# A change to a kernel

A Trainium2 kernel in raw Bass. Each change is traced through the code before it is run; then its result is given, and at the end why.

## The inputs

From the reference program:

~~~python
kernel_name = 'mk_xattn_ffn_d2_seqx_r8_3e7f0e'
~~~

The reference program's inputs, by name, type and shape:

~~~text
x: float32 [16, 128, 256]
ctx_2048: float32 [16, 128, 256]
L0_xattn_ssm_kernel: float32 [16, 256]
L0_xattn_D: float32 [16]
L0_ffn_gate_weight: float32 [16, 256]
L0_ffn_e_score_correction_bias: float32 [16]
L0_ffn_gate_w: float32 [16, 128, 256]
L0_ffn_up_w: float32 [16, 128, 256]
L0_ffn_down_w: float32 [16, 256, 128]
L0_ffn_sh_gate_w: float32 [256, 256]
L0_ffn_sh_up_w: float32 [256, 256]
L0_ffn_sh_down_w: float32 [256, 256]
L1_ffn_Wg: float32 [8, 256]
L1_ffn_W1: float32 [896, 256]
L1_ffn_W2: float32 [256, 896]
L1_ffn_W3: float32 [896, 256]
L1_ffn_A1: float32 [8, 32, 256]
L1_ffn_B1: float32 [8, 896, 32]
L1_ffn_A2: float32 [8, 32, 896]
L1_ffn_B2: float32 [8, 256, 32]
L1_ffn_A3: float32 [8, 32, 256]
L1_ffn_B3: float32 [8, 896, 32]
~~~

## The kernel

This version passes the check below. Parts that the changes do not touch are left out, as marked.

~~~python
import concourse.bass as bass
from concourse import mybir
from contextlib import ExitStack
FP32 = mybir.dt.float32
F32R = mybir.dt.float32r
BF16 = mybir.dt.bfloat16
FP16 = mybir.dt.float16
INT32 = mybir.dt.int32
ALU = mybir.AluOpType
ACT = mybir.ActivationFunctionType
AX = mybir.AxisListType
P = 128
BATCH = 16
SEQ = 128
DIM = 256
TOKENS = BATCH * SEQ
TILES = TOKENS // P
HALVES = DIM // P
EPS = 1e-5
HEADS = 16
HEAD_DIM = 8
CHUNK_B = 8
CHUNKS = BATCH // CHUNK_B
PAIRS = CHUNK_B * HEAD_DIM * HEAD_DIM
KPAD = 3 * P
GROUP_T = 512
TOKEN_GROUPS = TOKENS // GROUP_T
EXPERTS = 16
GROUPS = 4
TOP_GROUPS = 2
TOP_EXPERTS = 4
ROUTED_SCALE = 2.5
SHARED_BLOCKS = 2
FBLOCKS = EXPERTS + SHARED_BLOCKS
MOE_COLS = 3 * DIM
SHARED_STEPS = TOKEN_GROUPS * SHARED_BLOCKS
LAG = 2
W_ORDER = [EXPERTS + n for n in range(SHARED_BLOCKS)] + list(range(EXPERTS))
SPLIT_EARLY = HEADS // 2
STAGES, LATE_STAGES = 4, 2
BIG = 1e30
SENTINELS = 8 - TOP_EXPERTS
ROUTED_PAIRS = (TOKENS * TOP_EXPERTS // P + EXPERTS) // 2
# ... lines 44 to 51 stand in the diff
CTX_SLOTS = 3
LORA_EXPERTS = 8
RANK = 32
PICKS = 2
LORA_BLOCKS = 7
LORA_CHUNKS = LORA_BLOCKS + 1
LORA_COLS = 6 * DIM
def build(nc, a, out):
    x_rows = a["x"].rearrange("(t p) d -> p t d", p=P)
    out_rows = out.rearrange("(t p) d -> p t d", p=P)
    kpad_dram = nc.dram_tensor("kpad_scratch", [HEADS, KPAD], FP32).ap()
    y_dram = nc.dram_tensor("y_scratch", [TOKENS, ROW], FP32).ap()
    slots_dram = nc.dram_tensor("slots_scratch", [ROUTED_TILES * P, DIM], FP32).ap()
    with ExitStack() as whole:
        banks = [whole.enter_context(nc.psum_tensor(f"bank{i}", [P, 512], FP32)) for i in range(8)]
        def far(name, shape, dt=F32R):
            return whole.enter_context(nc.sbuf_tensor(name, shape, dt, side="right"))
        with ExitStack() as residual:
            def keep(name, shape, dt=FP32):
                return residual.enter_context(nc.sbuf_tensor(name, shape, dt))
            ident = keep("ident", [P, P])
            norm = (keep("stats", [P, TILES, 6]), keep("meanvar", [P, TILES, 2]), keep("rstd", [P, TILES]),
                    keep("minus_half", [P, TILES]))
            x_sb = keep("x_sb", [P, TILES, DIM])
            bias_sb, comb_idx = keep("bias_sb", [P, EXPERTS]), keep("comb_idx", [P, TILES, TOP_EXPERTS], INT32)
# ... lines 77 to 94 left out
def conv_phase(nc, memory, a, x_rows, kpad_dram, ident, x_sb, norm, q_t, w_hi, w_lo, banks):
    stats, meanvar, rstd, minus_half = norm
    def sb(name, shape, dt=FP32):
        return memory.enter_context(nc.sbuf_tensor(name, shape, dt))
# ... lines 99 to 107 left out
    TOEPLITZ_PARTS = ((0, 2), (2, HEADS // 2), (HEADS // 2, HEADS))
    with ExitStack() as s:
        def sem(name):
            return s.enter_context(nc.semaphore(name))
        kpad_zero, k_loaded, d_added, kpad_stored = map(sem, ("kpad_zero", "k_loaded", "d_added", "kpad_stored"))
        toeplitz_loaded = [sem(f"toeplitz_loaded{i}") for i in range(len(TOEPLITZ_PARTS))]
        x_loaded = [sem(f"x_loaded{i}") for i in range(QUARTERS)]
        ctx_loaded, ident_done = map(sem, ("ctx_loaded", "ident_done"))
        stats_done, mv_done, rstd_step = map(sem, ("stats_done", "mv_done", "rstd_step"))
        y_ready, q_transposed, q_copied = map(sem, ("y_ready", "q_transposed", "q_copied"))
        kv_ready, conv_done, prod_ready, reduced = map(sem, ("kv_ready", "conv_done", "prod_ready", "reduced"))
        hi_split, lo_split = sem("hi_split"), sem("lo_split")
        staged = [sem(f"staged{i}") for i in range(STAGES)]
# ... lines 121 to 124 left out
        def _(sp):
            for i in range(QUARTERS):
                sp.dma_start(x_sb[:, 4 * i:4 * i + 4, :], x_rows[:, 4 * i:4 * i + 4, :]).then_inc(x_loaded[i], 16)
            def load_toeplitz(part):
                first, end = TOEPLITZ_PARTS[part]
                sp.dma_start(toeplitz[:, first:end, :], bass.AP(kpad_dram.tensor, first * KPAD, [
                    [1, P], [KPAD, end - first], [1, 2 * P]])).then_inc(toeplitz_loaded[part], 16)
# ... lines 132 to 137 left out
            for k, n in enumerate(W_ORDER[:SPLIT_EARLY]):
# ... lines 139 to 142 left out
        def _(pool):
# ... lines 144 to 149 left out
            for i in range(QUARTERS):
                tiles = slice(4 * i, 4 * i + 4)
# ... lines 152 to 158 left out
            for h in range(HEADS):
# ... lines 160 to 164 left out
                for c in range(CHUNKS):
                    pool.wait_ge(conv_done, CHUNKS * h + c + 1)
                    for m in range(HALVES):
                        feat = ctx_t[:, m, :].rearrange("p (b t) -> p b t", t=SEQ)[
                            :, c * CHUNK_B:(c + 1) * CHUNK_B, bass.ds(h * HEAD_DIM, HEAD_DIM)]
                        last = nc.gpsimd.tensor_tensor(
                            kv[:, c, m, :].rearrange("p (b j i) -> p b j i", j=HEAD_DIM, i=HEAD_DIM),
                            feat.unsqueeze(2).broadcast_to(wide), feat.unsqueeze(3).broadcast_to(wide), ALU.mult)
                    last.then_inc(kv_ready, 1)
        @block.scalar
        def _(act):
# ... lines 176 to 184 left out
            for k, n in enumerate(W_ORDER[:SPLIT_EARLY]):
# ... lines 186 to 188 left out
        def _(pe):
# ... lines 190 to 199 left out
            for h in range(HEADS):
                for part, (first, _) in enumerate(TOEPLITZ_PARTS):
                    if h == first:
# ... lines 203 to 214 left out
        def _(dve):
            dve.wait_ge(k_loaded, 32)
            nc.vector.tensor_tensor(kpad[:, P - 1:P], kpad[:, P - 1:P], d_col[:, :], ALU.add).then_inc(d_added, 1)
            for i in range(QUARTERS + 1):
# ... lines 219 to 226 left out
                if i >= 1:
                    dve.wait_ge(rstd_step, 2 * i)
                    for t in range(4 * i - 4, 4 * i):
                        if t >= 4 and t % 2 == 0:
                            dve.wait_ge(q_transposed, t // 2 - 1)
                        last = nc.vector.tensor_scalar(y[:, t % 4, :], x_sb[:, t, :], meanvar[:, t, 0:1],
                                                       rstd[:, t:t + 1], ALU.subtract, ALU.mult)
# ... lines 234 to 236 left out
            for n in range(HEADS * CHUNKS):
# ... lines 238 to 241 left out
                for m in range(HALVES):
                    if n >= 1:
                        dve.wait_ge(reduced, HALVES * (n - 1) + m + 1)
                    nc.vector.tensor_tensor(
                        prod[:, m, :].rearrange("p (b j i) -> p b j i", j=HEAD_DIM, i=HEAD_DIM),
                        conv_banks[2 * c + m][:, :].rearrange("p (b j i) -> p b j i", j=HEAD_DIM, i=HEAD_DIM),
                        query[m].unsqueeze(2).broadcast_to(wide), ALU.mult).then_inc(prod_ready, 1)
# ... lines 249 to 255 left out
def conv_end_phase(nc, memory, a, y_dram, ident, x_sb, bias_sb, norm, q_t, x_hi, x_lo, banks):
    stats, meanvar, rstd, minus_half = norm
    def sb(name, shape, dt=FP32):
        return memory.enter_context(nc.sbuf_tensor(name, shape, dt))
# ... lines 260 to 264 left out
    with ExitStack() as s:
        def sem(name):
            return s.enter_context(nc.semaphore(name))
        att_turned, x_added, stats_done, mv_done, rstd_step, gate_loaded = map(sem, (
            "att_turned", "x_added", "stats_done", "mv_done", "rstd_step", "gate_loaded"))
        y_ready, turned, xt_copied, hi_done, lo_done, logits_done = map(
            sem, ("y_ready", "turned", "xt_copied", "hi_done", "lo_done", "logits_done"))
        y_stored = sem("y_stored")
# ... lines 273 to 284 left out
        def _(dve):
            for i in range(PAIRS_T + 1):
                if i < PAIRS_T:
                    tiles = slice(2 * i, 2 * i + 2)
# ... lines 289 to 296 left out
                if i >= 1:
                    n = i - 1
                    dve.wait_ge(rstd_step, 2 * n + 2)
                    for t in (2 * n, 2 * n + 1):
                        last = nc.vector.tensor_scalar(y[:, t, :], x_sb[:, t, :], meanvar[:, t, 0:1],
                                                       rstd[:, t:t + 1], ALU.subtract, ALU.mult)
# ... lines 303 to 309 left out
        def _(pool):
            for i in range(PAIRS_T + 2):
                if i < PAIRS_T:
                    tiles = slice(2 * i, 2 * i + 2)
# ... lines 314 to 318 left out
                if i >= 2:
                    n = i - 2
                    pool.wait_ge(hi_done, n + 1)
                    cols = slice(2 * P * n, 2 * P * (n + 1))
# ... lines 323 to 373 left out
def pick_first_max(dve_step, nc, values, shape, order, scratch):
    top, hit, top_hit = scratch
    top_wide, top_hit_wide = top.unsqueeze(2).broadcast_to(shape), top_hit.unsqueeze(2).broadcast_to(shape)
    dve_step(nc.vector.reduce_max(top, values, axis=AX.X))
    dve_step(nc.vector.tensor_tensor(hit, values, top_wide, ALU.is_equal))
    dve_step(nc.vector.tensor_tensor(hit, hit, order, ALU.mult))
    dve_step(nc.vector.reduce_max(top_hit, hit, axis=AX.X))
    dve_step(nc.vector.tensor_tensor(hit, hit, top_hit_wide, ALU.is_equal))
    dve_step(nc.vector.scalar_tensor_tensor(values, hit, -BIG, values, ALU.mult, ALU.add))
# ... lines 383 to 386 left out
    nc.gpsimd.wait_ge(step, 3 * n + 1)
    nc.gpsimd.tensor_tensor(rstd[:, tiles], rstd[:, tiles], minus_half[:, tiles], ALU.pow).then_inc(step, 1)
    nc.gpsimd.wait_ge(step, 3 * n + 2)
    nc.gpsimd.tensor_scalar_mul(rstd[:, tiles], rstd[:, tiles], SOFTMAX_SCALE).then_inc(step, 1)
def moe_phase(nc, memory, a, y_dram, slots_dram, ident, x_sb, bias_sb, comb_idx, x_hi, x_lo, w_hi, w_lo, ctx_ring,
              banks):
    def sb(name, shape, dt=FP32):
        return memory.enter_context(nc.sbuf_tensor(name, shape, dt))
    T, E, G, PER = TILES, EXPERTS, GROUPS, EXPERTS // GROUPS
    N_PICKS, h_cols = T * TOP_EXPERTS, 2 * P
    with nc.sbuf_tensor("lane_hot", [P, N_PICKS, P], FP16) as lane_hot:
        pass
    ht_hi, ht_lo = (sb(n, [P, 2, h_cols], F32R) for n in ("ht_hi", "ht_lo"))
    sl, h = (sb(n, [P, 2, h_cols]) for n in ("routed_silu", "routed_h"))
    y_out = sb("y_out", [P, Y_SLOTS, 2 * DIM])
    tile_hot, reached = sb("tile_hot", [P, N_PICKS, ROUTED_TILES], FP16), sb("reached", [P, ROUTED_TILES, E])
    is_expert = sb("is_expert", [P, ROUTED_TILES, E], BF16)
    scores, weights = sb("scores", [P, T, E]), sb("router_weights", [P, T, E])
    choice, rest = sb("choice", [P, T, E + SENTINELS]), sb("rest", [P, T, E + SENTINELS])
    order, best = sb("order", [P, G]), sb("best", [P, T, 8])
    pair_hi, pair_lo = sb("pair_hi", [P, T * G, 2]), sb("pair_lo", [P, T * G, 2])
    g_top, g_second, g_score, g_hit, g_mask, g_pen = (sb(n, [P, T, G]) for n in (
        "g_top", "g_second", "g_score", "g_hit", "g_mask", "g_pen"))
# ... lines 410 to 416 stand in the diff
    thresholds, upto = sb("thresholds", [P, T]), sb("upto", [P, E, E])
    per_expert = sb("per_expert", [P, E, E])
    tiles_of, tile_end, tile_start = (sb(n, [P, E]) for n in ("tiles_of", "tile_end", "tile_start"))
    tile_nums, tile_expert = sb("tile_nums", [P, ROUTED_TILES]), sb("tile_expert", [P, ROUTED_TILES])
    w_offset, slot_token = sb("w_offset", [P, ROUTED_TILES], INT32), sb("slot_token", [P, ROUTED_TILES], INT32)
    row_w, slot_w = sb("row_w", [P, 2, 2, E]), sb("slot_w", [P, 2, 2])
    rows_in = sb("rows_in", [P, ROW_SLOTS, ROW])
    stage = rows_in[:, :, :].rearrange("p s d -> p (s d)")[:, 0:LATE_STAGES * MOE_COLS].rearrange(
        "p (s c) -> p s c", s=LATE_STAGES)
    late = W_ORDER[SPLIT_EARLY:]
    silu, act = (sb(n, [P, 2, GROUP_T]) for n in ("moe_silu", "moe_act"))
    act_hi, act_lo = (sb(n, [P, 2, GROUP_T], F32R) for n in ("moe_act_hi", "moe_act_lo"))
    xt_hi, xt_lo = act_hi, act_lo
    gate_banks, up_banks, out_banks = banks[0:2], banks[2:4], banks[4:6]
    rank_bank, table_bank = banks[6], banks[7]
    turn_banks, gu_banks, y_banks, ht_bank = banks[0:2], banks[2:4], banks[4:6], banks[6]
    w_flat = [w[:, :, :].rearrange("p n c -> p (n c)") for w in (w_hi, w_lo)]
    with ExitStack() as s:
        def sem(name):
            return s.enter_context(nc.semaphore(name))
        order_done, sigmoid_done, step, picked_ready, weights_ready, weights_stored = map(sem, (
            "order_done", "sigmoid_done", "step", "picked_ready", "weights_ready", "weights_stored"))
        gu_done, silu_done, prod_done, hi_done, lo_done, down_done, x_added = map(sem, (
# ... lines 440 to 447 stand in the diff
        h_turned, ht_high, ht_low, y_copied, ctx_loaded = map(sem, (
            "h_turned", "ht_high", "ht_low", "y_copied", "ctx_loaded"))
        block = s.enter_context(nc.Block())
        def late_splits(m):
            return range(m * len(late) // SHARED_STEPS, (m + 1) * len(late) // SHARED_STEPS)
        STEPS_ROUTED = ROUTED_PAIRS + 4
        def of_pairs(q):
            return SHARED_STEPS + q
        @block.sync
        def _(sp):
            for k, n in enumerate(late):
                if k >= LATE_STAGES:
                    sp.wait_ge(hi_split, 2 * (k - LATE_STAGES) + 1)
                sp.dma_start(stage[:, k % LATE_STAGES, :], a["moe_weights"][n]).then_inc(staged[k % LATE_STAGES], 16)
            sp.wait_ge(weights_ready, 1)
            sp.dma_start(y_dram.rearrange("(t p) d -> p t d", p=P)[:, :, DIM:ROW], weights[:, :, :])\
              .then_inc(weights_stored, 16)
            for b in range(CTX_SLOTS):
                load_ctx(sp, a, ctx_ring, b, ctx_loaded)
            for q in range(ROUTED_PAIRS):
                sp.wait_ge(y_copied, q + 1)
                sp.dma_start(slots_dram.rearrange("(i p) d -> p i d", p=P)[:, 2 * q:2 * q + 2, :],
                             y_out[:, q % Y_SLOTS, :].rearrange("p (k d) -> p k d", k=2))\
# ... lines 471 to 475 left out
        def _(pe):
            def shared_gate_up(m):
# ... lines 478 to 480 left out
                for bank, off in ((gate_banks[m % 2], 0), (up_banks[m % 2], P)):
                    for c in range(HALVES):
                        cols = slice(c * DIM + off, c * DIM + off + P)
                        w = w_hi[:, n, cols], w_lo[:, n, cols]
                        x = x_hi[:, c, token:token + GROUP_T], x_lo[:, c, token:token + GROUP_T]
                        for k, (wp, xp) in enumerate(split_products(w, x)):
                            last = nc.tensor.matmul(bank[:, :], wp, xp, start=(c == 0 and k == 0),
                                                    stop=(c == HALVES - 1 and k == 2))
                last.then_inc(gu_done, 1)
            def shared_down(m):
                n, first, last_one = EXPERTS + m % SHARED_BLOCKS, m % 2 == 0, m % 2 == 1
                pe.wait_ge(lo_done, m + 1)
                if first and m >= 2:
                    pe.wait_ge(x_added, m)
                for t in range(GROUP_T // P):
                    rows = slice(t * P, (t + 1) * P)
                    w = w_hi[:, n, 2 * DIM:3 * DIM], w_lo[:, n, 2 * DIM:3 * DIM]
                    for k, (ap, wp) in enumerate(split_products((act_hi[:, m % 2, rows], act_lo[:, m % 2, rows]), w)):
                        last = nc.tensor.matmul(out_banks[t // 2][:, (t % 2) * DIM:(t % 2 + 1) * DIM], ap, wp,
                                                start=(first and k == 0 and t % 2 == 0),
                                                stop=(last_one and k == 2), skip_group_check=True)
                last.then_inc(down_done, 1)
            def slot_ranks():
                pe.wait_ge(order_done, 4)
                pe.wait_ge(picked_ready, 1)
                nc.tensor.matmul(rank_bank[:, 0:T * E], below[:, :], picked[:, :, :], start=True, stop=False,
                                 skip_group_check=True)
                for t in range(T):
                    last = nc.tensor.matmul(rank_bank[:, (t + 1) * E:(T + 1) * E], ones[:, :],
# ... lines 510 to 517 stand in the diff
                                            start=(n == 0), stop=(n == N_PICKS - 1))
                last.then_inc(table_done, 1)
            for m in range(LAG):
                shared_gate_up(m)
            for m in range(SHARED_STEPS):
                if m + LAG < SHARED_STEPS:
# ... lines 524 to 531 stand in the diff
                    w_offset[0:1, 2 * q:2 * (q + LOAD_PAIRS)], [mybir.EngineType.PE], min_val=0,
                    max_val=(E - 1) * MOE_COLS,
                    skip_runtime_bounds_check_because="VectorE clamps the expert to 0..E-1 before the offset is made")
                for k in range(LOAD_PAIRS):
                    offset[q + k] = values[2 * k:2 * k + 2]
            def turn_rows(q):
                pe.wait_ge(gathered[q % (ROW_SLOTS // 2)], 32 * (2 * q // ROW_SLOTS + 1))
                if q >= 2:
                    pe.wait_ge(xt_low, q - 1)
                else:
                    pe.wait_ge(prod_done, SHARED_STEPS)
                for c in range(HALVES):
                    for k in range(2):
                        last = nc.tensor.transpose(turn_banks[q % 2][:, (2 * c + k) * P:(2 * c + k + 1) * P],
                                                   rows_in[:, (2 * q + k) % ROW_SLOTS, c * P:(c + 1) * P], ident[:, :])
                last.then_inc(turned, 1)
            def gate_up(q):
                if q == 0:
                    pe.wait_ge(lo_split, 16 * len(late))
                pe.wait_ge(xt_low, q + 1)
                if q >= 2:
                    pe.wait_ge(prod_done, of_pairs(q - 1))
                for k in range(2):
                    for c in range(HALVES):
                        rows = slice((2 * c + k) * P, (2 * c + k + 1) * P)
                        w = [v[:, bass.ds(offset[q][k] + c * DIM, DIM)] for v in w_flat]
                        for j, (xp, wp) in enumerate(split_products((xt_hi[:, q % 2, rows], xt_lo[:, q % 2, rows]), w)):
                            last = nc.tensor.matmul(gu_banks[q % 2][:, k * DIM:(k + 1) * DIM], xp, wp,
                                                    start=(c == 0 and j == 0), stop=(c == HALVES - 1 and j == 2))
                last.then_inc(gu_done, 1)
# ... lines 562 to 569 left out
            def down(q):
# ... lines 571 to 575 left out
                for k in range(2):
                    rows = slice(k * P, (k + 1) * P)
                    w = [v[:, bass.ds(offset[q][k] + 2 * DIM, DIM)] for v in w_flat]
                    for j, (hp, wp) in enumerate(split_products((ht_hi[:, q % 2, rows], ht_lo[:, q % 2, rows]), w)):
# ... lines 580 to 583 left out
            pe.wait_ge(offsets_ready, 1)
# ... lines 585 to 597 left out
        def _(act_eng):
            def silu_of(m):
                act_eng.wait_ge(gu_done, m + 1)
# ... lines 601 to 606 left out
            nc.scalar.activation(scores[:, :, :], banks[7][:, 0:T * E].rearrange("p (t e) -> p t e", e=E),
                                 ACT.Sigmoid).then_inc(sigmoid_done, 1)
            silu_of(0)
            for m in range(SHARED_STEPS):
                if m + 1 < SHARED_STEPS:
# ... lines 612 to 623 left out
            def rows_high(q):
                act_eng.wait_ge(turned, q + 1)
                if q >= 2:
                    act_eng.wait_ge(gu_done, of_pairs(q - 1))
                else:
                    act_eng.wait_ge(down_done, SHARED_STEPS)
# ... lines 630 to 635 left out
            def gate_silu(q):
                act_eng.wait_ge(gu_done, of_pairs(q + 1))
# ... lines 638 to 652 left out
        def _(pool):
# ... lines 654 to 665 left out
            for out, base, pattern, partition in (
                    (thresholds, 0, [[P, T]], 0), (expert_ids, 0, [[1, E]], 0), (token_ids, 0, [[P, T]], 1),
                    (tile_nums, 0, [[1, ROUTED_TILES]], 0), (tile_ids, 0, [[1, ROUTED_TILES]], 0),
                    (lanes, 1, [[1, P]], 0)):
# ... lines 670 to 672 left out
            for m in range(SHARED_STEPS):
# ... lines 674 to 682 left out
            pool.wait_ge(table_ready, 1)
            pool.wait_ge(weights_stored, 16)
            pool.wait_ge(hi_split, 2 * len(late))
            for i in range(ROUTED_TILES):
# ... lines 687 to 694 left out
        def _(dve):
# ... lines 696 to 702 left out
            wide_g, wide_e = [P, T, G], [P, T, E]
            def group_scores():
                dve.wait_ge(sigmoid_done, 1)
                dve_step(nc.vector.tensor_tensor(choice[:, :, 0:E], scores[:, :, :],
                                                 bias_sb[:, :].unsqueeze(1).broadcast_to([P, T, E]), ALU.add))
# ... lines 708 to 719 left out
            def pick_group(n):
                hit = pick_first_max(dve_step, nc, g_score[:, :, :], wide_g,
                                     order[:, :].unsqueeze(1).broadcast_to(wide_g),
                                     (top[:, :], g_hit[:, :, :], top_hit[:, :]))
                if n == 0:
                    dve_step(nc.vector.tensor_copy(g_mask[:, :, :], hit))
                else:
                    dve_step(nc.vector.tensor_tensor(g_mask[:, :, :], g_mask[:, :, :], hit, ALU.add))
            def drop_groups():
                dve_step(nc.vector.tensor_scalar(g_pen[:, :, :], g_mask[:, :, :], BIG, -BIG, ALU.mult, ALU.add))
                for per_group, op in ((g_mask, ALU.mult), (g_pen, ALU.add)):
                    for g in range(G):
                        of_group = choice[:, :, g * PER:(g + 1) * PER]
                        last = nc.vector.tensor_tensor(
                            of_group, of_group, per_group[:, :, g:g + 1].broadcast_to([P, T, PER]), op)
                    dve_step(last)
            def best_experts():
                for t in range(T):
                    last = nc.vector.max(best[:, t, :], choice[:, t, :])
                dve_step(last)
            def take_out():
                for t in range(T):
# ... lines 742 to 745 left out
            def expert_weights():
                dve_step(nc.vector.scalar_tensor_tensor(weights[:, :, :], rest[:, :, 0:E], -2 * BIG, scores[:, :, :],
                                                        ALU.is_lt, ALU.mult))
# ... lines 749 to 752 left out
                nc.vector.tensor_tensor(weights[:, :, :], weights[:, :, :],
                                        w_sum[:, :].unsqueeze(2).broadcast_to(wide_e), ALU.mult)\
                  .then_inc(weights_ready, 1)
            def shared_product(m):
                dve.wait_ge(silu_done, m + 1)
                if m >= 2:
                    dve.wait_ge(lo_done, m - 1)
                nc.vector.tensor_tensor(act[:, m % 2, :], silu[:, m % 2, :], up_banks[m % 2][:, :],
                                        ALU.mult).then_inc(prod_done, 1)
            def add_to_x(g):
                dve.wait_ge(down_done, SHARED_BLOCKS * (g + 1))
                for o in range(2):
                    rows = x_sb[:, 4 * g + 2 * o:4 * g + 2 * o + 2, :]
                    nc.vector.tensor_tensor(rows, rows, out_banks[o][:, :].rearrange("p (t d) -> p t d", t=2),
                                            ALU.add).then_inc(x_added, 1)
            def tile_ranges():
                dve.wait_ge(ranks_done, 1)
                counts = rank_bank[:, T * E:(T + 1) * E]
                square = [P, E, E]
                dve_step(nc.vector.tensor_tensor(per_expert[:, :, :], counts.unsqueeze(2).broadcast_to(square),
                                                 thresholds[:, :].unsqueeze(1).broadcast_to(square), ALU.is_gt))
                dve_step(nc.vector.reduce_sum(tiles_of[:, :], per_expert[:, :, :], axis=AX.X))
                dve_step(nc.vector.tensor_tensor(per_expert[:, :, :], upto[:, :, :],
                                                 tiles_of[:, :].unsqueeze(1).broadcast_to(square), ALU.mult))
                dve_step(nc.vector.reduce_sum(tile_end[:, :], per_expert[:, :, :], axis=AX.X))
                dve_step(nc.vector.tensor_tensor(tile_start[:, :], tile_end[:, :], tiles_of[:, :], ALU.subtract))
            def slots():
                ranks = rank_bank[:, 0:T * E].rearrange("p (t e) -> p t e", e=E)
                dve_step(nc.vector.scalar_tensor_tensor(
                    slot[:, :, :], tile_start[:, :].unsqueeze(1).broadcast_to(wide_e), float(P), ranks,
                    ALU.mult, ALU.add))
                dve_step(nc.vector.scalar_tensor_tensor(slot[:, :, :], slot[:, :, :], 1.0, picked[:, :, :],
                                                        ALU.add, ALU.mult))
                for t in range(T):
                    last = nc.vector.max(slot_best[:, t, :], slot[:, t, :])
                dve_step(last)
                dve_step(nc.vector.tensor_scalar(tile_at[:, :, :], slot_best[:, :, :], 1.0 / P,
                                                 -(1.0 / P) - 0.49609375, ALU.mult, ALU.add))
                dve_step(nc.vector.tensor_scalar_add(tile_at[:, :, :], tile_at[:, :, :], ROUNDING))
# ... lines 792 to 820 stand in the diff
                nc.vector.tensor_scalar_mul(w_offset[:, :], tile_expert[:, :], float(MOE_COLS))\
                  .then_inc(offsets_ready, 1)
                nc.vector.tensor_scalar_add(comb_idx[:, :, :], slot_best[:, :, 0:TOP_EXPERTS], -1.0)
                dve_step(nc.vector.tensor_tensor(
# ... lines 825 to 852 stand in the diff
                dve.wait_ge(ht_high, q + 1)
                if q >= 2:
                    dve.wait_ge(down_done, of_pairs(q - 1))
                nc.vector.tensor_tensor(ht_lo[:, q % 2, :], ht_bank[:, (q % 2) * DIM:(q % 2 + 1) * DIM],
                                        ht_hi[:, q % 2, :].bitcast(FP32), ALU.subtract).then_inc(ht_low, 1)
            def weight_products(q):
                dve.wait_ge(gathered[q % (ROW_SLOTS // 2)], 32 * (2 * q // ROW_SLOTS + 1))
                slot0 = 2 * q % ROW_SLOTS
                nc.vector.tensor_tensor(row_w[:, q % 2, :, :], rows_in[:, slot0:slot0 + 2, DIM:ROW],
                                        is_expert[:, 2 * q:2 * q + 2, :], ALU.mult).then_inc(w_mul, 1)
            def slot_weights(q):
                dve.wait_ge(w_mul, q + 1)
                nc.vector.reduce_sum(slot_w[:, q % 2, :], row_w[:, q % 2, :, :], axis=AX.X).then_inc(w_found, 1)
            def rows_low(q):
                dve.wait_ge(hi_done, of_pairs(q + 1))
                if q >= 2:
                    dve.wait_ge(gu_done, of_pairs(q - 1))
                nc.vector.tensor_tensor(xt_lo[:, q % 2, :], turn_banks[q % 2][:, :],
                                        xt_hi[:, q % 2, :].bitcast(FP32), ALU.subtract).then_inc(xt_low, 1)
            def hidden(q):
                dve.wait_ge(silu_done, of_pairs(q + 1))
                dve.wait_ge(w_found, q + 1)
                if q >= 2:
                    dve.wait_ge(h_turned, q - 1)
                for k in range(2):
                    cols = slice(k * P, (k + 1) * P)
                    last = nc.vector.scalar_tensor_tensor(
                        h[:, q % 2, cols], sl[:, q % 2, cols], slot_w[:, q % 2, k:k + 1],
                        gu_banks[q % 2][:, k * DIM + P:(k + 1) * DIM], ALU.mult, ALU.mult)
# ... lines 882 to 898 left out
TG = 2
# ... lines 900 to 904 left out
ROW_TILES = 2
# ... lines 906 to 917 left out
def tail_phase(nc, memory, a, slots_dram, out_rows, ident, x_sb, comb_idx, norm, w_hi, w_lo, ctx_ring, banks):
    stats, meanvar, rstd, minus_half = norm
    def sb(name, shape, dt=FP32):
        return memory.enter_context(nc.sbuf_tensor(name, shape, dt))
    T, E = TILES, LORA_EXPERTS
    stage = sb("lora_stage", [P, STAGE_SLOTS, W_COLS])
    rows_back = sb("rows_back", [P, ROW_TILES, TOP_EXPERTS * DIM])
    y, scaled, z = (sb(n, [P, TG, DIM]) for n in ("att_y", "att_scaled", "lora_y"))
    weights = sb("att_weights", [P, TG, HALVES, DIM])
    minus_top, total, inverse = (sb(n, [P, T, HALVES]) for n in ("att_minus_top", "att_total", "att_inverse"))
    stats2, meanvar2, rstd2 = sb("stats2", [P, T, 6]), sb("meanvar2", [P, T, 2]), sb("rstd2", [P, T])
# ... lines 929 to 945 left out
    with ExitStack() as s:
        def sem(name):
            return s.enter_context(nc.semaphore(name))
        ctx_loaded = [sem(f"ctx_loaded{i}") for i in range(CTX_SLOTS)]
        staged = [sem(f"lora_staged{i}") for i in range(STAGE_SLOTS)]
        gathered = [sem(f"gathered{t}") for t in range(ROW_TILES)]
        hi_split, lo_split, gate_loaded, order_done, ident_cast, stored = map(sem, (
            "lora_hi_split", "lora_lo_split", "gate_loaded", "order_done", "ident_cast", "stored"))
        added, att_stats, att_mv, att_rstd, y_ready, scores_done, top_done, exp_done, inverse_done, scaled_done = map(
            sem, ("added", "att_stats", "att_mv", "att_rstd", "y_ready", "scores_done", "top_done", "exp_done",
                  "inverse_done", "scaled_done"))
        att_done, x_added, stats_done, mv_done, rstd_step, z_ready, turned, xt_copied, x_hi_done, x_low = map(
            sem, ("att_done", "x_added", "stats_done", "mv_done", "rstd_step", "z_ready", "turned", "xt_copied",
                  "x_hi_done", "x_low"))
        logits_done, exp_ready, probs_exp, step, picks_ready, masks_spread, rw_spread, masks_copied, rw_copied = map(
            sem, ("logits_done", "exp_ready", "probs_exp", "step", "picks_ready", "masks_spread", "rw_spread",
                  "masks_copied", "rw_copied"))
        a_done, am_mul, am_hi_done, am_lo_dve, am_lo_pool = map(sem, (
            "a_done", "am_mul", "am_hi_done", "am_lo_dve", "am_lo_pool"))
        first_done, second_done, silu_done, prod_done, weighted, both_done, hi_done, lo_done, down_done = map(sem, (
            "first_done", "second_done", "silu_done", "prod_done", "weighted", "both_done", "hi_done", "lo_done",
            "down_done"))
        terms_done = [sem("second_terms_done"), sem("both_terms_done")]
        t_mul, t_sum, t_hi_done, t_lo_done, out_done, out_added = map(sem, (
# ... lines 970 to 974 left out
        def _(sp):
# ... lines 976 to 992 left out
            for S in range(FIRST_STEP, END_STEP):
# ... lines 994 to 997 left out
                if n == 1 and attention_group(S) is not None:
                    for t in (TG * (g + 1), TG * (g + 1) + 1):
                        if t + CTX_SLOTS < T:
# ... lines 1001 to 1005 left out
        def _(pe):
            def weight_cols(chunk, which, c):
                cols = slice(which * DIM + c * P, which * DIM + (c + 1) * P)
                return w_hi[:, chunk, cols], w_lo[:, chunk, cols]
            def base(F):
# ... lines 1011 to 1017 left out
                for w in range(2):
                    for c in range(HALVES):
                        x = x_hi[:, g % 2, c, :], x_lo[:, g % 2, c, :]
                        for k, (wp, xp) in enumerate(split_products(weight_cols(n, w, c), x)):
                            nc.tensor.matmul(x_banks[F % 2][:, w * GT:(w + 1) * GT], wp, xp,
                                             start=(w == 0 and c == 0 and k == 0), stop=False, skip_group_check=True)
            def low_rank(F, kind):
# ... lines 1025 to 1030 left out
                for w in range(2):
                    for half in range(HALVES):
                        cols = slice(half * GT, (half + 1) * GT)
                        am = am_hi[:, kind, w, cols], am_lo[:, kind, w, cols]
                        for k, (wp, ap) in enumerate(split_products(weight_cols(n, 2 + w, half), am)):
# ... lines 1036 to 1038 left out
            def low_rank_in(g):
# ... lines 1040 to 1043 left out
                for w in range(2):
                    for half in range(HALVES):
                        for c in range(HALVES):
                            cols = slice(w * 2 * DIM + c * DIM + half * P, w * 2 * DIM + c * DIM + (half + 1) * P)
                            w_parts = w_hi[:, FB, cols], w_lo[:, FB, cols]
                            x = x_hi[:, g % 2, c, :], x_lo[:, g % 2, c, :]
                            for k, (wp, xp) in enumerate(split_products(w_parts, x)):
# ... lines 1051 to 1053 left out
            def terms(F, which):
# ... lines 1055 to 1058 left out
                for half in range(HALVES):
                    hid = hid_hi[:, F % 2, which, :], hid_lo[:, F % 2, which, :]
                    for j, (wp, hp) in enumerate(split_products(weight_cols(n, 5, half), hid)):
# ... lines 1062 to 1065 left out
            def down(F):
# ... lines 1067 to 1069 left out
                for t in range(TG):
                    rows = slice(t * P, (t + 1) * P)
                    w = w_hi[:, n, 4 * DIM:5 * DIM], w_lo[:, n, 4 * DIM:5 * DIM]
                    for k, (hp, wp) in enumerate(split_products(
                            (hid_hi[:, F % 2, BOTH, rows], hid_lo[:, F % 2, BOTH, rows]), w)):
# ... lines 1075 to 1078 left out
            def low_rank_out(g):
                pe.wait_ge(t_lo_done, g + 1)
                for t in range(TG):
                    for half in range(HALVES):
                        rows = slice(t * P, (t + 1) * P)
                        cols = slice(4 * DIM + half * DIM, 4 * DIM + (half + 1) * DIM)
                        w = w_hi[:, FB, cols], w_lo[:, FB, cols]
                        for k, (hp, wp) in enumerate(split_products((t_hi[:, half, rows], t_lo[:, half, rows]), w)):
# ... lines 1087 to 1126 left out
            def spread_picks(G):
# ... lines 1128 to 1130 left out
                for kind in range(PICKS):
                    for half in range(HALVES):
                        for k in range(TG):
                            picked = masks[:, k, kind, half * 4:(half + 1) * 4, :].rearrange("p e r -> p (e r)")
                            cols = slice(half * GT + k * P, half * GT + (k + 1) * P)
# ... lines 1136 to 1140 left out
                for pick in range(PICKS):
                    for k in range(TG):
                        last = nc.tensor.matmul(out_banks[G % 2][:, pick * GT + k * P:pick * GT + (k + 1) * P],
                                                rw[:, k, pick:pick + 1].broadcast_to([P, P]), ident[:, :], start=True,
# ... lines 1145 to 1272 left out
        def _(pool):
            def gather(t, slots):
                for k in slots:
# ... lines 1276 to 1281 left out
            def gathers(S):
                G, n = S // FB + 2, S % FB
                if G < NG:
                    first, second = TG * G, TG * G + 1
                    for t, slots in ({0: ((first, (0, 1)),), 1: ((first, (2, 3)), (second, (0,))),
                                      2: ((second, (1,)),), 3: ((second, (2, 3)),)}).get(n, ()):
                        gather(t, slots)
            def weight(F, k):
# ... lines 1290 to 1292 left out
                nc.gpsimd.tensor_tensor(f[:, F % 2, k, :], f[:, F % 2, k, :], rw_sb[:, F // FB % 2, k, :], ALU.mult)\
# ... lines 1294 to 1306 left out
            def router_rstd(G):
                tiles = slice(TG * G, TG * G + TG)
# ... lines 1309 to 1317 left out
            for t in range(TG):
                gather(t, range(TOP_EXPERTS))
            nc.gpsimd.iota(order[:, :], pattern=[[-1, E]], base=E, channel_multiplier=0,
                           allow_small_or_imprecise_dtypes=True).then_inc(order_done, 1)
            for S in range(FIRST_STEP, END_STEP):
                g, n = S // FB, S % FB
                G = attention_group(S)
                if n == 0 and G is not None:
                    pool.wait_ge(att_mv, TG * (G + 1))
                    attention_rstd(nc, norm, slice(TG * G, TG * G + TG), att_rstd, G)
# ... lines 1328 to 1344 left out
        def _(dve):
# ... lines 1346 to 1351 left out
            def low_weights(k):
                dve.wait_ge(hi_split, k + 1)
                cols = slice((k % 2) * W_COLS, (k % 2 + 1) * W_COLS)
# ... lines 1355 to 1357 left out
            def add_routed(t):
                rows, half = rows_back[:, t % ROW_TILES, :], 2 * DIM
                dve.wait_ge(gathered[t % ROW_TILES], 16 * TOP_EXPERTS * (t // ROW_TILES + 1))
                nc.vector.tensor_tensor(rows[:, 0:half], rows[:, 0:half], rows[:, half:2 * half], ALU.add)\
                  .then_inc(added, 1)
                for k in range(2):
                    dve.wait_ge(added, 3 * t + k + 1)
                    nc.vector.tensor_tensor(x_sb[:, t, :], x_sb[:, t, :], rows[:, k * DIM:(k + 1) * DIM], ALU.add)\
# ... lines 1366 to 1370 left out
            def normalize(G):
# ... lines 1372 to 1374 left out
                for k in range(TG):
                    b = TG * G + k
                    nc.vector.tensor_scalar(y[:, k, :], x_sb[:, b, :], meanvar[:, b, 0:1], rstd[:, b:b + 1],
                                            ALU.subtract, ALU.mult).then_inc(y_ready, 1)
# ... lines 1379 to 1398 left out
            def add_attention(G):
                tiles = slice(TG * G, TG * G + TG)
# ... lines 1401 to 1411 left out
            def router_input(G):
# ... lines 1413 to 1415 left out
                for k in range(TG):
                    t = TG * G + k
                    last = nc.vector.tensor_scalar(z[:, k, :], x_sb[:, t, :], meanvar2[:, t, 0:1], rstd2[:, t:t + 1],
                                                   ALU.subtract, ALU.mult)
                last.then_inc(z_ready, 1)
            def router_shift(G):
# ... lines 1422 to 1426 left out
                nc.vector.tensor_tensor(probs[:, :, :], logits, prob_sum[:, :].unsqueeze(2).broadcast_to(wide),
                                        ALU.subtract).then_inc(exp_ready, 1)
            def router_probs(G):
# ... lines 1430 to 1432 left out
                dve_step(nc.vector.tensor_tensor(probs[:, :, :], probs[:, :, :],
                                                 prob_sum[:, :].unsqueeze(2).broadcast_to(wide), ALU.mult))
            def router_picks(G):
# ... lines 1436 to 1439 left out
                hit_wide = hit[:, :, :].unsqueeze(3).broadcast_to([P, TG, E, RANK])
                for k in range(PICKS):
                    pick_first_max(dve_step, nc, probs[:, :, :], wide, order[:, :].unsqueeze(1).broadcast_to(wide),
# ... lines 1443 to 1450 left out
                nc.vector.tensor_tensor(rw[:, :, :].rearrange("p t k -> p k t"), top[:, :, :],
                                        prob_sum[:, :].unsqueeze(1).broadcast_to([P, PICKS, TG]), ALU.mult)\
                  .then_inc(picks_ready, 1)
            def inputs_product(g, u):
# ... lines 1455 to 1460 left out
                nc.vector.tensor_tensor(mix[:, w, :], att_banks[w][:, :], masks_sb[:, g % 2, kind, :], ALU.mult)\
# ... lines 1462 to 1467 left out
            def product(F, k):
                dve.wait_ge(silu_done, 2 * F + k + 1)
                nc.vector.tensor_tensor(f[:, F % 2, k, :], f[:, F % 2, k, :], x_banks[F % 2][:, GT:2 * GT], ALU.mult)\
# ... lines 1471 to 1476 left out
            def masked_terms(g):
                dve.wait_ge(am_lo_pool, 2 * min(g + 2, NG))
                dve.wait_ge(am_lo_dve, 2 * min(g + 2, NG))
                for which in (SECOND, BOTH):
                    dve.wait_ge(terms_done[which], FB * (g + 1))
                    nc.vector.tensor_tensor(mix[:, which, :], term_banks[which][:, :], masks_sb[:, g % 2, 1 - which, :],
                                            ALU.mult).then_inc(t_mul, 1)
# ... lines 1484 to 1487 left out
            def add_out(g):
                tiles = slice(TG * g, TG * g + TG)
# ... lines 1490 to 1547 left out
def lora_weights(inputs):
# ... lines 1549 to 1555 left out
    a2 = get("A2").reshape(DIM, -1).T
    chunks = []
    for n in range(LORA_BLOCKS):
        fs = slice(n * P, (n + 1) * P)
        chunks.append(np.concatenate([rows_in_halves(m) for m in (
            get("W1")[fs].T, get("W3")[fs].T, b1[:, fs], b3[:, fs])] + [get("W2").T[fs], a2[fs]], axis=1))
    chunks.append(np.concatenate([rows_in_halves(m) for m in (
        get("A1").reshape(DIM, DIM).T, get("A3").reshape(DIM, DIM).T,
        get("B2").transpose(0, 2, 1).reshape(DIM, DIM))], axis=1))
    return np.stack(chunks)
def moe_weights(inputs):
# ... lines 1567 to 1571 left out
    down = blocks(np.asarray(inputs["L0_ffn_down_w"]).transpose(0, 2, 1).reshape(-1, DIM),
                  np.asarray(inputs["L0_ffn_sh_down_w"]).T)
    in_rows = np.stack([w.reshape(FBLOCKS, P, HALVES, P).transpose(0, 3, 2, 1) for w in (gate, up)], axis=3)
    return np.concatenate([in_rows.reshape(FBLOCKS, P, 2 * DIM), down.reshape(FBLOCKS, P, DIM)], axis=2)
def kernel(**inputs):
# ... lines 1577 to 1582 left out
    arrays = {
# ... lines 1584 to 1586 left out
        "moe_gate": np.asarray(inputs["L0_ffn_gate_weight"]).T.reshape(HALVES, P, EXPERTS).transpose(1, 0, 2),
# ... lines 1588 to 1590 left out
        "lora_gate": np.asarray(inputs["L1_ffn_Wg"]).T.reshape(HALVES, P, LORA_EXPERTS).transpose(1, 0, 2),
# ... lines 1592 to 1603 left out
~~~

## The check

Each version is built for the chip and then run in the instruction-level simulator with its race detector on. The run must end, and the outputs must be finite and agree with the reference within bounds. A version can fail by a data race, a semaphore race, a deadlock, NaN or inf, wrong values, a read of memory that it has not written, or a refusal by the build. The simulator fills memory that was never written with NaN and refuses most reads of bytes that still belong to an earlier tile. The race detector takes semaphore waits and drains, with what follows from them, as order. Queue order serves between TensorE's matmuls and transposes, except in the row-tile case below; on another engine it does not order a compute instruction's write after an earlier compute instruction's read, whatever the distance. It also counts as data races, when nothing orders them, two engines on one PSUM bank and 32-partition quadrant, reads included; two matmuls from different row tiles of one tiling mode into one bank and quadrant; and two Pool instructions in which different Q7 cores both read or both write the same 16 partitions, the cores being counted from each operand's start partition. A wait on an engine's compute instruction covers its earlier compute instructions. Most reads of SBUF or PSUM bytes last written under another tensor's name are refused, padding included.

## Change 1, to the kernel above

~~~diff
--- before.py
+++ after.py
@@ -44,8 +44,8 @@
 ROUTED_TILES = 2 * ROUTED_PAIRS
 ROW = DIM + EXPERTS
 ROW_SLOTS, Y_SLOTS = 8, 4
-RANK_STEP = 4
-HOT_TILES = 4
+RANK_STEP = 1
+TABLE_PARTS = {6: (0, 8), 7: (8, 16)}
 LOAD_PAIRS = 10
 ROUNDING = 1.5 * 2 ** 23
 SOFTMAX_SCALE = DIM ** -0.5
@@ -410,7 +410,7 @@
     top, top_hit, w_sum = (sb(n, [P, T]) for n in ("top", "top_hit", "w_sum"))
     picked, slot = sb("picked", [P, T, E], BF16), sb("slot", [P, T, E])
     slot_best, tile_at = sb("slot_best", [P, T, 8]), sb("tile_at", [P, T, 8])
-    tile_of, lane_of = (sb(n, [P, T, 8], FP16) for n in ("tile_of", "lane_of"))
+    tile_of, lane_of = (sb(n, [P, T, 8]) for n in ("tile_of", "lane_of"))
     below, ones = sb("below", [P, P], BF16), sb("ones", [P, P], BF16)
     lanes, tile_ids = sb("lanes", [P, P], FP16), sb("tile_ids", [P, ROUTED_TILES], FP16)
     token_ids, expert_ids = sb("token_ids", [P, T]), sb("expert_ids", [P, E])
@@ -440,8 +440,8 @@
             "gu_done", "silu_done", "prod_done", "hi_done", "lo_done", "down_done", "x_added"))
         hi_split, lo_split = map(sem, ("hi_split", "lo_split"))
         staged = [sem(f"staged{i}") for i in range(LATE_STAGES)]
-        ranks_done, tile_hit, hot_ready, table_done, offsets_ready, table_ready = map(sem, (
-            "ranks_done", "tile_hit", "hot_ready", "table_done", "offsets_ready", "table_ready"))
+        ranks_done, hot_ready, table_done, offsets_ready, table_ready = map(sem, (
+            "ranks_done", "hot_ready", "table_done", "offsets_ready", "table_ready"))
         gathered = [sem(f"gathered{i}") for i in range(ROW_SLOTS // 2)]
         y_stored = [sem(f"y_stored{i}") for i in range(Y_SLOTS)]
         turned, xt_low, w_mul, w_found = map(sem, ("turned", "xt_low", "w_mul", "w_found"))
@@ -510,8 +510,8 @@
                                             picked[:, t:t + 1, :].broadcast_to([P, T - t, E]), start=False,
                                             stop=(t == T - 1), skip_group_check=True)
                 last.then_inc(ranks_done, 1)
-            def slot_table():
-                for n in range(N_PICKS):
+            def slot_table(first, end):
+                for n in range(first * TOP_EXPERTS, end * TOP_EXPERTS):
                     if n % TOP_EXPERTS == 0:
                         pe.wait_ge(hot_ready, n // TOP_EXPERTS + 1)
                     last = nc.tensor.matmul(table_bank[:, 0:ROUTED_TILES], lane_hot[:, n, :], tile_hot[:, n, :],
@@ -524,8 +524,9 @@
                     shared_gate_up(m + LAG)
                 if m == RANK_STEP:
                     slot_ranks()
+                if m in TABLE_PARTS:
+                    slot_table(*TABLE_PARTS[m])
                 shared_down(m)
-            slot_table()
             offset = {}
             def load_offsets(q):
                 _, values = nc.values_load_multi_w_load_instructions(
@@ -792,29 +793,18 @@
                 dve_step(nc.vector.tensor_scalar_add(tile_of[:, :, :], tile_at[:, :, :], -ROUNDING))
                 dve_step(nc.vector.scalar_tensor_tensor(lane_of[:, :, :], tile_of[:, :, :], -float(P),
                                                         slot_best[:, :, :], ALU.mult, ALU.add))
-            def one_hots():
-                for t in range(0, T, HOT_TILES):
-                    def spread(v, width):
-                        return v[:, t:t + HOT_TILES, 0:TOP_EXPERTS].unsqueeze(3).broadcast_to(
-                            [P, HOT_TILES, TOP_EXPERTS, width])
-                    def ids(v, width):
-                        return v[:, :].unsqueeze(1).unsqueeze(1).broadcast_to([P, HOT_TILES, TOP_EXPERTS, width])
-                    rows = slice(t * TOP_EXPERTS, (t + HOT_TILES) * TOP_EXPERTS)
-                    nc.vector.tensor_tensor(tile_hot[:, rows, :].rearrange("p (t k) i -> p t k i", k=TOP_EXPERTS),
-                                            ids(tile_ids, ROUTED_TILES), spread(tile_of, ROUTED_TILES),
-                                            ALU.is_equal).then_inc(tile_hit, 1)
-                    nc.vector.tensor_tensor(lane_hot[:, rows, :].rearrange("p (t k) l -> p t k l", k=TOP_EXPERTS),
-                                            ids(lanes, P), spread(lane_of, P), ALU.is_equal)
-                    dve.wait_ge(tile_hit, t // HOT_TILES + 1)
-                    for u in range(t, t + HOT_TILES):
-                        rows = slice(u * TOP_EXPERTS, (u + 1) * TOP_EXPERTS)
-                        nc.vector.tensor_scalar_mul(tile_hot[:, rows, :], tile_hot[:, rows, :], token_ids[:, u:u + 1])\
-                          .then_inc(hot_ready, 1)
+            def one_hots(t):
+                for k in range(TOP_EXPERTS):
+                    n = t * TOP_EXPERTS + k
+                    nc.vector.tensor_scalar(lane_hot[:, n, :], lanes[:, :], lane_of[:, t, k:k + 1], None, ALU.is_equal)
+                    last = nc.vector.tensor_scalar(tile_hot[:, n, :], tile_ids[:, :], tile_of[:, t, k:k + 1],
+                                                   token_ids[:, t:t + 1], ALU.is_equal, ALU.mult)
+                last.then_inc(hot_ready, 1)
             def tile_experts():
                 by_tile = [P, ROUTED_TILES, E]
                 dve_step(nc.vector.tensor_tensor(reached[:, :, :], tile_nums[:, :].unsqueeze(2).broadcast_to(by_tile),
                                                  tile_end[:, :].unsqueeze(1).broadcast_to(by_tile), ALU.is_ge))
-                dve.wait_ge(table_done, 1)
+                dve.wait_ge(table_done, len(TABLE_PARTS))
                 nc.vector.tensor_copy(slot_token[:, :], table_bank[:, 0:ROUTED_TILES]).then_inc(table_ready, 1)
                 dve_step(nc.vector.reduce_sum(tile_expert[:, :], reached[:, :, :], axis=AX.X))
                 dve_step(nc.vector.tensor_scalar_min(tile_expert[:, :], tile_expert[:, :], float(E - 1)))
@@ -825,28 +815,30 @@
                     is_expert[:, :, :], tile_expert[:, :].unsqueeze(2).broadcast_to(by_tile),
                     expert_ids[:, :].unsqueeze(1).broadcast_to(by_tile), ALU.is_equal))
             group_scores()
-            shared_product(0)
             dve.wait_ge(order_done, 1)
             pick_group(0)
+            shared_product(0)
+            pick_group(1)
             shared_product(1)
-            pick_group(1)
             drop_groups()
+            best_experts()
             shared_product(2)
-            best_experts()
             take_out()
             shared_product(3)
             add_to_x(0)
             expert_weights()
+            tile_ranges()
             shared_product(4)
+            slots()
             shared_product(5)
-            add_to_x(1)
-            tile_ranges()
-            shared_product(6)
-            slots()
-            shared_product(7)
-            add_to_x(2)
-            dve.wait_ge(gu_done, SHARED_STEPS)
-            one_hots()
+            for t in range(T):
+                one_hots(t)
+                if t == 1:
+                    add_to_x(1)
+                if t in (4, 8):
+                    shared_product(6 if t == 4 else 7)
+                if t == T - 4:
+                    add_to_x(2)
             tile_experts()
             add_to_x(3)
             def hidden_low(q):
~~~

### Trace

1. The diff, hunk by hunk.
 - `RANK_STEP` goes 4 to 1, `HOT_TILES` goes, and `TABLE_PARTS = {6: (0, 8), 7: (8, 16)}` arrives.
 - `tile_of`, `lane_of` go from FP16 to FP32, `[P, 16, 8]`.
 - Semaphore `tile_hit` is dropped.
 - `slot_table(first, end)` covers a range of picks in `table_bank` (bank 7) and is called at m = 6 and 7, before `shared_down(m)`.
 - `one_hots(t)` makes one tile's hots by `tensor_scalar`, with one `hot_ready` increment per t.
 - `table_done` is awaited at 2.
 - The Vector order is rearranged, and `dve.wait_ge(gu_done, SHARED_STEPS)` goes.

2. Constants. TOKENS = 2048, T = 16, N_PICKS = 64, ROUTED_PAIRS = (64 + 16) / 2 = 40, ROUTED_TILES = 80, TOKEN_GROUPS = 4, SHARED_STEPS = 8. TABLE_PARTS gives n = 0..31 and n = 32..63, so all 64 picks appear once. `start=(n == 0)` fires once, `stop` at n = 63.

3. Space. `tile_of` and `lane_of` grow from 256 to 512 bytes each, 512 bytes in all. The growth is small and the total cannot be formed.

4. Does the early `slot_ranks` deadlock? PE runs gate_up 0, 1; m=0: gate_up(2), down(0); m=1: gate_up(3), then `pe.wait_ge(picked_ready, 1)`, then down(1). The increment of `picked_ready` is in left-out lines; its name and the order point to `take_out`. Before `take_out`, Vector runs shared_product 0, 1, 2. Product 2 needs `silu_done` 3, hence gu_done 3, issued before the wait, and `lo_done` 1, the low half of step 0. None of these needs down(1). Product 3, after `take_out`, needs gu_done 4, also issued before the wait. The activation side's waits at 612 to 623 are left out. A double-buffered `act_hi` would need down(0) for step 2, and that is already issued. No cycle is visible.

5. Middle steps. `add_to_x(0)` waits down_done 2, from down(1), which follows `slot_ranks`; `picked_ready` is already given. `tile_ranges` waits `ranks_done` 1, also given. Product 4 needs gate_up(4) at m=2, whose buffer needs product 2. down(2) waits `x_added` 2, given by `add_to_x(0)`. Product 5 needs gate_up(5) at m=3, issued after down(2) and freed by product 3.

6. The last steps. Vector does one_hots(0), one_hots(1), then `add_to_x(1)`, which waits down_done 4 from m=3 and takes `x_added` to 4. PE at m=4 issues gate_up(6), then down(4), which wants `x_added` 4. At t=4 product 6 needs gu_done 7, from m=4, and lo_done 5. At m=5 gate_up(7) uses the odd buffers freed by product 5, and down(5) needs lo_done 6. At m=6 PE waits `hot_ready` 1..8, given after t=7. Only product 6 stands before that, and it does not need m=6. At t=8 product 7 needs gu_done 8, from m=5, and lo_done 6.

7. Could down(6) and t=12 wait on each other? down(6) waits `x_added` 6. `add_to_x(2)` at t=12 waits down_done 6, which down(5) supplied. After t=15 `hot_ready` is 16, so the second part at m=7 runs. `tile_experts` waits `table_done` 2, one from each call. down(7) follows, and `add_to_x(3)` waits down_done 8 last. The chain drains.

8. Does splitting the table group damage its sum? The Trainium skill's PSUM page says that `first_mm` clears bits in its own bank and quadrants. Between the parts only down(6) runs, into banks 4 and 5; the gate and up banks are 0 to 3. Bank 7 keeps its partial sum. The sigmoid's read of bank 7 precedes `sigmoid_done`, on which the whole Vector chain to `hot_ready` stands. Bank 6 is written at m=1; `ht_bank` use comes in the routed part, after all of this in PE order.

9. What did the removed gu_done wait protect? `lane_hot` is 64 × 128 × 2 = 16384 bytes and its space is reused by `ht_hi`, `ht_lo` (4096 together), `sl`, `h` (4096) and `y_out` (4 × 512 × 4 = 8192), exactly 16384. Are any of these touched in the shared steps? `silu`, `act`, `act_hi`, `act_lo`, `x_hi` and the weights are other tensors. Routed `sl` is written only after `gu_done, of_pairs(q + 1)`, PE work that follows both `slot_table` calls, so the table matmuls have finished reading. `tile_hot` is not released. Nothing printed depended on the removed wait for these bytes.

10. Same-engine order with `tile_hit` gone. The old code wrote `tile_hot` and then multiplied it in place, which needed the wait. Now one instruction does `ALU.is_equal, ALU.mult` and writes each row once. The inputs `tile_of` and `lane_of` of the one-hots end in `dve_step`, whose body is left out but is the helper used between these dependent Vector steps. Rows n = 4t + k never overlap.

11. Is `lane_hot` covered by `hot_ready`? The increment sits on the k=3 `tile_hot` instruction, after all four `lane_hot` writes; a wait on it covers earlier ones. PE waits t + 1 at n = 4t.

12. Operands. `tile_of[:, t, k:k+1]` and `token_ids[:, t:t+1]` are both FP32; the Trainium skill's Vector page requires two pointer scalars to share a dtype, and FP32 now satisfies it. Both are `[P, 1]`. The `None` second scalar carries only `is_equal`. Tensor input and output are FP16 in SBUF.

13. Values. tile ids 0..79, lanes 1..128 and tokens up to 2047 are exact in FP16. `lane_of` = slot_best − 128·tile_of lies in 1..128, as before. is_equal then mult yields the token or 0, the same product as earlier.

14. Who writes `lanes`, `tile_ids`, `token_ids`? Pool iotas, with partly hidden increments. Vector reaches them through `ranks_done`, behind PE's `order_done` 4. `thresholds`, from the same loop, is read in `tile_ranges` on that same chain. Whether count 4 covers the last iota of the loop is in left-out lines; no printed line shows a gap.

15. Weighing. No cycle, reused byte or illegal operand was found. The riskiest new access is the early write of `lane_hot` over shared space, closed by the routed tensors' first use behind `gu_done, of_pairs(q + 1)`. The hidden `order_done` increments and unseen activation waits leave some doubt. The forecast is a pass.

Verdict before the run: it passes the check (chance of passing: 83 in 100).

### Result

The version failed with a data race.

~~~text
RaceCondition: Single-core race (core 0)
WRITE(lane_hot) without proper synchronization with prior op READ(moe_x_hi) which is PE instruction #394, but this WRITE is only synchronized with PE instructions through #373.
Prior Instruction I-1496 :  PE Matmult out=[dt.float32@bank3_set:[[512, 128], [1, 512]]] in=[dt.float32r@moe_x_hi_set+1536:[[4096, 128], [1, 512]], dt.float32r@moe_w_lo_set+13184:[[13824, 128], [1, 128]]] start_tensor_calc=False stop_tensor_calc=False tile_size=(128, 128) tile_position=(0, 0) 
Current Instruction I-6039 : DVE TensorScalarPtr out=[dt.float16@lane_hot_set+3072:[[8192, 128], [1, 128]]] in=[dt.float16@lanes_set:[[128, 128], [1, 128]], dt.float32@lane_of_set+48:[[128, 128], [1, 1]]] op0=AluOpType.is_equal reverse0=False op1=AluOpType.bypass reverse1=False apply_transpose=False is_tensor_scalar_addr=False is_scalar_tensor_tensor=False is_tensor_tensor_scan=False negate_second_output=False 
~~~

## Trying a fix

The message sets Vector's `lane_hot` write at element 3072, row n = 24, t = 6, k = 0 (`lane_of` + 48 agrees), against PE #394. That read of `moe_x_hi` at 1536 into bank 3 belongs to `shared_gate_up(7)`; Vector has seen PE only through #373. Row 24 starts at byte 6144, as does element 1536, so `lane_hot` likely lies on `x_hi` from its first byte, and `tile_hot` likely on `x_lo`. The removed `dve.wait_ge(gu_done, SHARED_STEPS)` ordered this. Now product 6 proves only gu_done 7, while product 7 comes after t = 8. A repair can supply gu_done 8 before t = 6. Before all of `one_hots` it would deadlock: gate_up(7) follows down(4), which needs `x_added` 4 from `add_to_x(1)` after t = 1.

~~~diff
--- before.py
+++ after.py
@@ -833,4 +833,6 @@
             shared_product(5)
             for t in range(T):
+                if t == 6:
+                    dve.wait_ge(gu_done, SHARED_STEPS)
                 one_hots(t)
                 if t == 1:
~~~

From t = 6 every hot write follows all shared gate and up matmuls. Earlier `lane_hot` rows reach only token groups 0 to 2, proved read by gu_done 6 through product 5. No cycle appears: gate_up(7) is issued at m = 5, before the first `hot_ready` wait, and needs only products and adds already done. Remaining doubt lies in the unseen placement of `x_lo` and a fault behind this one, such as bank 7 or routed reuse; a pass is likely. Chance of passing: 87 in 100.

The patched version passed the check.

The run confirms the missing order: with `gu_done` 8 awaited before t = 6, the version passes; it was not run on a chip. The patch cures the fault, giving up overlap of t = 6 to 8 with gate_up(7); later tiles already stood behind product 7. By the printed lines the same wait could also stand before t = 2, after `add_to_x(1)`; that was not run. "needs only products and adds" is too narrow: down(4) also waits `lo_done` 5. The placements of `x_hi` and `x_lo` and gate_up(7)'s own waits are guesses at left-out lines.

## Why change 1 failed

The deciding rule comes from the message: a write needs synchronization with another engine's earlier read of the same bytes, whatever names the two tensors bear. The Trainium skill's overview calls unsynced access by parallel engines a real hazard. Before the change both the deleted wait and product 7 stood ahead of `one_hots()`, so all shared gate and up matmuls had finished reading. On a chip the matmul could read one-hots as x; not run.

The trace in hindsight. Step 9 went wrong: "Nothing printed depended on the removed wait for these bytes." It asked only who uses the `lane_hot` space afterwards (`ht_hi`, `sl`, `h`, `y_out`), and assumed that no earlier tensor was still being read there. It dismissed `x_hi` because it is another tensor. The `pass` block shows only that later tensors reuse the bytes of `lane_hot`; that these bytes are also those of `x_hi` is shown by the message, since the lines that place `x_hi` are left out.

The printed clue was the deleted wait itself. It counted all eight gate-up steps, whose matmuls read `x_hi`, `x_lo` and the weights, and it stood directly before `one_hots()`. The other half of the change is the new order: product 7, whose `silu_done` 8 also stands behind that count, moved from before all one-hots to after t = 8, so t = 6 and t = 7 lost both orders.

Step 15 named the right access but closed it with a wait that comes after the `lane_hot` writes, which cannot order them behind an earlier read.

Step 6 says only product 6 stands before `hot_ready` 8; `add_to_x(1)` does too, though it needs only `down_done` 4, so no deadlock follows.

To carry over. When a change removes a wait ahead of writes to a tensor that overlays others, or moves such writes ahead of a wait, list the earlier readers which that wait covered, and find for each write the count still guaranteed; later users of the space do not answer this.
